# A change to a kernel

A Trainium2 kernel in raw Bass for eight cores. Each change is traced through the code before it is run; then its result is given, and at the end why.

## The inputs

From the reference program:

~~~python
kernel_name = 'mk_prb_d1_jaxref_1024_7dd415'
def setup_inputs(seed: int = 0):
    np.random.seed(seed)
    _w = jnp.asarray
    def _L0_attn_setup():
        import jax, jax.numpy as jnp
        from jax import lax
        import numpy as np
        import math
        EMBED_DIM = 1024
        NUM_HEADS = 16
        REDUCTION = 2
        key = jax.random.key(seed)
        ks = jax.random.split(key, 11)
        B, N, C = (2, 4096, EMBED_DIM)
        s = 1.0 / math.sqrt(C)
        return {'x': jax.random.normal(ks[0], (B, N, C), jnp.float32), 'q_w': jax.random.normal(ks[1], (C, C), jnp.float32) * s, 'q_b': jax.random.normal(ks[2], (C,), jnp.float32) * s, 'k_w': jax.random.normal(ks[3], (C, C), jnp.float32) * s, 'k_b': jax.random.normal(ks[4], (C,), jnp.float32) * s, 'v_w': jax.random.normal(ks[5], (C, C), jnp.float32) * s, 'v_b': jax.random.normal(ks[6], (C,), jnp.float32) * s, 'conv_w': jax.random.normal(ks[7], (C, 1, 3), jnp.float32) * 0.5, 'conv_b': jax.random.normal(ks[8], (C,), jnp.float32) * 0.1, 'out_w': jax.random.normal(ks[9], (C, C), jnp.float32) * s, 'out_b': jax.random.normal(ks[10], (C,), jnp.float32) * s}
    _L0_attn_in = _L0_attn_setup()
    def _L0_ffn_setup():
        import jax, jax.numpy as jnp
        import numpy as np
        EPS = 1e-08
        def _ternary_linear(x, w):
            alpha = jnp.mean(jnp.abs(w))
            w_t = jnp.sign(w) * (jnp.abs(w) > 0.5 * alpha).astype(w.dtype)
            w_q = w + jax.lax.stop_gradient(w_t - w)
            d = x.shape[-1]
            rms = jnp.sqrt(jnp.sum(x * x, axis=-1, keepdims=True)) / jnp.sqrt(jnp.asarray(d, x.dtype))
            x_norm = x / (rms + EPS)
            return jnp.einsum('bsd,fd->bsf', x_norm, w_q)
        key = jax.random.key(seed)
        k1, k2, k3 = jax.random.split(key, 3)
        d_model, d_ff = (1024, 4096)
        B, S = (4, 4096)
        x = jax.random.normal(k1, (B, S, d_model), dtype=jnp.float32)
        w_up = jax.random.normal(k2, (d_ff, d_model), dtype=jnp.float32) * 0.02
        w_down = jax.random.normal(k3, (d_model, d_ff), dtype=jnp.float32) * 0.02
        return {'x': x, 'w_up': w_up, 'w_down': w_down}
    _L0_ffn_in = _L0_ffn_setup()
    _d = {
        "L0_attn_x": _L0_attn_in["x"],
        "L0_attn_q_w": _L0_attn_in["q_w"],
        "L0_attn_q_b": _L0_attn_in["q_b"],
        "L0_attn_k_w": _L0_attn_in["k_w"],
        "L0_attn_k_b": _L0_attn_in["k_b"],
        "L0_attn_v_w": _L0_attn_in["v_w"],
        "L0_attn_v_b": _L0_attn_in["v_b"],
        "L0_attn_conv_w": _L0_attn_in["conv_w"],
        "L0_attn_conv_b": _L0_attn_in["conv_b"],
        "L0_attn_out_w": _L0_attn_in["out_w"],
        "L0_attn_out_b": _L0_attn_in["out_b"],
        "L0_ffn_w_up": _L0_ffn_in["w_up"],
        "L0_ffn_w_down": _L0_ffn_in["w_down"],
    }
    _x0 = _d["L0_attn_x"]
    _d["L0_attn_x"] = jax.random.normal(jax.random.fold_in(jax.random.key(seed), 1), (2, 8192, 1024), dtype=_x0.dtype)
    del _x0
    return _d
~~~

## The kernel

This version passes the check below. Parts that the changes do not touch are left out, as marked.

~~~python
import numpy as np
import ml_dtypes
from contextlib import ExitStack
import concourse.bass as bass
import concourse.mybir as mybir
from concourse.bass_utils import run_bass_kernel_spmd
F32 = mybir.dt.float32
BF16 = mybir.dt.bfloat16
AF = mybir.ActivationFunctionType
ALU = mybir.AluOpType
AX = mybir.AxisListType
S, NQ, D, H, F = 8192, 2048, 1024, 16, 4096
CKV, QTS = 512, 512
G = D // 128
FG = F // 128
KV = S // 2
KVG = KV // 128
NCH = KV // CKV
NQT = NQ // QTS
QSUB = QTS // 128
DH = D // H
SCALE = 1.0 / float(np.sqrt(DH))
NB = 4
NJC = S // (128 * NB)
NJO = NQ // (128 * NB)
NLN = NJC + NJO
CS = 2 * CKV
CW = CS + 128
NJ = CKV // 128
VROW = H * 65
WA = 2048
WT = 1024
NALPHA = 32
NTERN = 64
NBLK = G * NQT
def w_tile(w, width, it):
    rows, cols = w.shape
    if cols >= width:
        r, c = divmod(it, cols // width)
        return (w[r * 128:(r + 1) * 128, c * width:(c + 1) * width],
                [[width, 128], [1, width]])
    rpt = 128 * (width // cols)
    return (w[it * rpt:(it + 1) * rpt, :].rearrange("(a p) c -> p a c", p=128),
            [[width, 128], [cols, rpt // 128], [1, cols]])
def wait_all(eng, pairs):
    for s, v in pairs:
        eng.wait_ge(s, v)
def alpha_after(i):
    return range(min(NALPHA, 2 * i), min(NALPHA, 2 * (i + 1)))
def build_nc():
    nc = bass.Bass("TRN2", target_bir_lowering=False)
    def din(name, shape):
        return nc.dram_tensor(name, shape, F32, kind="ExternalInput")
# ... lines 54 to 62 left out
    y = nc.dram_tensor("y", [NQ, D], F32, kind="ExternalOutput")
    ident_in = nc.dram_tensor("ident", [128, 128], BF16, kind="ExternalInput")
    xn_fm_sc = nc.dram_tensor("xn_fm_sc", [D, S], BF16)
    xn_own_fm_sc = nc.dram_tensor("xn_own_fm_sc", [D, NQ], BF16)
    r1_sc = nc.dram_tensor("r1_sc", [NQ, 1], F32)
    wq_bf = nc.dram_tensor("wq_bf", [D, D], BF16)
    wk_bf = nc.dram_tensor("wk_bf", [D, D], BF16)
    wv_bf = nc.dram_tensor("wv_bf", [D, D], BF16)
    wo_bf = nc.dram_tensor("wo_bf", [D, D], BF16)
    kt_sc = nc.dram_tensor("kt_sc", [D, KV], BF16)
    vp_sc = nc.dram_tensor("vp_sc", [KV, VROW], BF16)
    wup_t_sc = nc.dram_tensor("wup_t_sc", [F, D], BF16)
    wdn_t_sc = nc.dram_tensor("wdn_t_sc", [D, F], BF16)
    wupT_sc = nc.dram_tensor("wupT_sc", [D, F], BF16)
    wdnT_sc = nc.dram_tensor("wdnT_sc", [F, D], BF16)
    es = ExitStack()
    def sb(name, shape, dt, scope=es):
        return scope.enter_context(nc.sbuf_tensor(name, shape, dt))
    def sem(name):
        return es.enter_context(nc.semaphore(name))
    def sems(name, n):
        return [sem(f"{name}{i}") for i in range(n)]
    qb_sb = sb("qb_sb", [128, G], F32)
    kb_sb = sb("kb_sb", [128, G], F32)
    vb_sb = sb("vb_sb", [128, G], F32)
    cb_sb = sb("cb_sb", [128, G], F32)
    cw_sb = sb("cw_sb", [128, 3 * G], F32)
    ones_bf = sb("ones_bf", [128, 1], BF16)
    ones_row_f = sb("ones_row_f", [1, 128], F32)
    ones_row_b = sb("ones_row_b", [1, 128], BF16)
    ob_row = sb("ob_row", [1, D], F32)
    obc = sb("obc", [128, D], F32)
    den = sb("den", [1, 1024], F32)
    rec = sb("rec", [1, 1024], F32)
    recb = sb("recb", [1, 1024], BF16)
# ... lines 98 to 107 left out
    absb = [sb(f"absb{i}", [128, WA], BF16, scope_w) for i in range(3)]
# ... lines 109 to 117 left out
    scope_kv = ExitStack()
    kwT = sb("kwT", [128, G * D], BF16, scope_kv)
    vwT = sb("vwT", [128, G * D], BF16, scope_kv)
    xnc = [sb(f"xnc{i}", [128, G * CW], BF16, scope_kv) for i in range(2)]
    xdT = [sb(f"xdT{i}", [128, G * CKV], BF16, scope_kv) for i in range(2)]
    cacc = [sb(f"cacc{i}", [128, CKV], F32, scope_kv) for i in range(2)]
    ktb = [sb(f"ktb{i}", [128, CKV], BF16, scope_kv) for i in range(2)]
    vpb = [sb(f"vpb{i}", [128, VROW], BF16, scope_kv) for i in range(2)]
    scope_kv.close()
    scope_w.close()
    attnT = sb("attnT", [128, G * NQ], BF16)
    scope_q = ExitStack()
    qTall = sb("qTall", [128, G * NQ], BF16, scope_q)
    scope_qp = ExitStack()
    qwT = sb("qwT", [128, G * D], BF16, scope_qp)
    xnT = sb("xnT", [128, G * QTS], BF16, scope_qp)
    scope_qp.close()
    scope_at = ExitStack()
    tmpn = sb("tmpn", [64, 1024], F32, scope_at)
    PTW = [sb(f"PTW{i}", [128, 1024], BF16, scope_at) for i in range(2)]
    rawb = sb("rawb", [65, 1024], F32, scope_at)
    bcsb = sb("bcsb", [64, 1024], F32, scope_at)
    ktg = [sb(f"ktg{i}", [128, KV], BF16, scope_at) for i in range(2)]
    vg = [sb(f"vg{i}", [128, KVG * 130], BF16, scope_at) for i in range(2)]
    twb = [sb(f"twb{i}", [128, WT], F32, scope_at) for i in range(2)]
    tb = [sb(f"tb{i}", [128, WT], BF16, scope_at) for i in range(2)]
    tbf = [sb(f"tbf{i}", [128, WT], BF16, scope_at) for i in range(2)]
    rtb = [sb(f"rtb{i}", [128, WT], BF16, scope_at) for i in range(2)]
    scope_at.close()
    scope_q.close()
# ... lines 148 to 151 left out
    h2s = [sb(f"h2s{i}", [128, QTS], BF16) for i in range(4)]
# ... lines 153 to 155 left out
    pW3 = es.enter_context(nc.psum_tensor("pw3", [128, 1024], F32))
    pG, pH = pW3[:, 0:512], pW3[:, 512:1024]
    pAL = [pG, pH]
    scope_t = ExitStack()
    pT = [scope_t.enter_context(nc.psum_tensor(f"pt{i}", [128, 1024], BF16))
          for i in range(2)]
    scope_t.close()
    pW = [es.enter_context(nc.psum_tensor(f"pw{i}", [128, 1024], F32))
          for i in range(3)] + [pW3]
    ps = [pW[i // 2][:, (i % 2) * 512:(i % 2) * 512 + 512] for i in range(8)]
    pE, pF = ps[4], ps[5]
    d_cast, d_small = sem("d_cast"), sem("d_small")
    v_const, p_obc, v_obc = sem("v_const"), sem("p_obc"), sem("v_obc")
    d_x, d_wa = sems("d_x", 3), sems("d_wa", 2)
    v_stat, v_aggr, a_ln, a_rs, v_nmr = (sem(n) for n in ("v_stat", "v_aggr", "a_ln", "a_rs", "v_nmr"))
    a_sq, v_r1, d_r1 = sem("a_sq"), sem("v_r1"), sem("d_r1")
    a_norm, p_tp, v_fm = sem("a_norm"), sem("p_tp"), sem("v_fm")
    d_fm = sems("d_fm", 2)
    a_abs, p_al, v_al = sem("a_abs"), sem("p_al"), sem("v_al")
    d_kvw, v_zp, v_conv = sem("d_kvw"), sem("v_zp"), sem("v_conv")
    d_xnc, d_kt, d_vp = sems("d_xnc", 2), sems("d_kt", 2), sems("d_vp", 2)
    p_k, v_k, p_v, v_v = sem("p_k"), sem("v_k"), sem("p_v"), sem("v_v")
    v_half, p_thr, v_thr = sem("v_half"), sem("p_thr"), sem("v_thr")
    d_qw, p_q, a_q = sem("d_qw"), sem("p_q"), sem("a_q")
    d_xq = sems("d_xq", 2)
    d_kv = sems("d_kv", 2)
    p_qk, a_e, p_av = sem("p_qk"), sem("a_e"), sem("p_av")
    v_raw, v_den, p_bc, v_bc, v_rcp, v_num, v_att = (
        sem(n) for n in ("v_raw", "v_den", "p_bc", "v_bc", "v_rcp", "v_num", "v_att"))
    d_tl, d_ts, d_rl, d_rs = sems("d_tl", 2), sems("d_ts", 2), sems("d_rl", 2), sems("d_rs", 2)
    v_cmp, v_tern = sem("v_cmp"), sem("v_tern")
    d_fw, d_r1r, p_b1, v_b1 = sem("d_fw"), sem("d_r1r"), sem("p_b1"), sem("v_b1")
    d_xf = sems("d_xf", 2)
    v_xn, p_up, a_g, v_h2, p_h2 = (sem(n) for n in ("v_xn", "p_up", "a_g", "v_h2", "p_h2"))
    a_l2, a_e2, v_s2, v_q2, v_rb, p_b2, v_b2 = (
        sem(n) for n in ("a_l2", "a_e2", "v_s2", "v_q2", "v_rb", "p_b2", "v_b2"))
    d_wd, d_res, d_y = sems("d_wd", 2), sems("d_res", 2), sems("d_y", 2)
    g_hs, p_dn, v_ob, v_y = sem("g_hs"), sem("p_dn"), sem("v_ob"), sem("v_y")
    SMALL = (4 * G + G + 2) * 16
    def n_slot(n, slot, of=2):
        return (n - slot + of - 1) // of
    ln_end = [(a_norm, NLN), (p_tp, NLN * NB), (v_fm, NLN * NB), (a_abs, NALPHA), (p_al, NALPHA),
              (v_al, 2), (d_fm[0], 16 * NLN // 2), (d_fm[1], 16 * NLN // 2), (d_r1, 16 * NJO)]
    kv_end = [(v_conv, 3 * G * NCH), (p_v, 8 * NCH), (v_v, 8 * NCH), (v_k, 8 * NCH),
              (d_kt[0], 16 * 4 * NCH), (d_kt[1], 16 * 4 * NCH),
              (d_vp[0], 16 * 2 * NCH), (d_vp[1], 16 * 2 * NCH), (v_thr, 6)]
    q_end = [(p_q, 8 * NQT), (a_q, 8 * NQT)]
    at_end = [(p_av, NBLK * KVG), (v_att, 2 * NBLK), (p_bc, NBLK),
              (d_rs[0], 16 * 32), (d_rs[1], 16 * 32)]
    def ln_src(i):
        return (x_ctx, xn_fm_sc, i * NB * 128) if i < NJC else (x_own, xn_own_fm_sc, (i - NJC) * NB * 128)
    w_pair = (w_up, w_down)
    def sp_program(e):
        for vec, t in ((q_b, qb_sb), (k_b, kb_sb), (v_b, vb_sb), (conv_b, cb_sb)):
# ... lines 210 to 216 left out
        for i in range(NLN):
# ... lines 218 to 223 left out
            for j in alpha_after(i):
                if j >= 2:
                    e.wait_ge(a_abs, j - 1)
                src_w, ap = w_tile(w_pair[j // 16], WA, j % 16)
                e.dma_start(out=bass.AP(wbuf[j % 2], 0, ap), in_=src_w).then_inc(d_wa[j % 2], 16)
        wait_all(e, ln_end)
        e.wait_ge(d_cast, 64)
        for wsc, t in ((wk_bf, kwT), (wv_bf, vwT)):
            for g in range(G):
                e.dma_start(out=t[:, g * D:(g + 1) * D], in_=wsc[0:D, g * 128:(g + 1) * 128],
                            transpose=True).then_inc(d_kvw, 16)
        for c in range(NCH):
            if c == 0:
                e.wait_ge(v_zp, 1)
                e.dma_start(out=bass.AP(xnc[0], 128, [[G * CW, 128], [CW, G], [1, CS]]),
                            in_=xn_fm_sc[0:D, 0:CS].rearrange("(g p) c -> p g c", p=128)
# ... lines 240 to 248 left out
        for g in range(G):
            e.dma_start(out=qwT[:, g * D:(g + 1) * D], in_=wq_bf[0:D, g * 128:(g + 1) * 128],
                        transpose=True).then_inc(d_qw, 16)
        for qt in range(NQT):
            if qt >= 1:
# ... lines 254 to 257 left out
        wait_all(e, q_end)
        for g in range(G):
            if g >= 2:
                e.wait_ge(p_av, (g - 1) * NQT * KVG)
            e.dma_start(out=ktg[g % 2][:, :], in_=kt_sc[g * 128:(g + 1) * 128, :]).then_inc(d_kv[g % 2], 16)
            e.dma_start(out=vg[g % 2][:, :],
                        in_=bass.AP(vp_sc, 2 * g * 65, [[VROW, 128], [128 * VROW, KVG], [1, 130]])
                        ).then_inc(d_kv[g % 2], 16)
            for qt in range(NQT):
                for j in range((g * NQT + qt) * 4, (g * NQT + qt) * 4 + 4):
                    b = j % 2
                    if j < NTERN:
                        if j >= 2:
                            e.wait_ge(d_ts[b], 16 * (j // 2))
                        src_w, ap = w_tile(w_pair[j // 32], WT, j % 32)
                        e.dma_start(out=bass.AP(twb[b], 0, ap), in_=src_w).then_inc(d_tl[b], 16)
                    else:
                        r = j - NTERN
# ... lines 276 to 281 left out
                        else:
                            src_t = wdn_t_sc[0:WT, (r - 32) * 128:(r - 31) * 128]
                        e.dma_start(out=rtb[b][:, :], in_=src_t, transpose=True).then_inc(d_rl[b], 16)
        wait_all(e, at_end)
        for g in range(G):
            e.dma_start(out=wupT[:, g * F:(g + 1) * F],
                        in_=wupT_sc[g * 128:(g + 1) * 128, 0:F]).then_inc(d_fw, 16)
            e.dma_start(out=owT[:, g * D:(g + 1) * D], in_=wo_bf[0:D, g * 128:(g + 1) * 128],
                        transpose=True).then_inc(d_fw, 16)
        for qt in range(NQT):
            q0 = qt * QTS
# ... lines 293 to 350 left out
        for qt in range(NQT):
# ... lines 352 to 361 left out
    def act_program(s):
        s.wait_ge(v_const, 1)
        for i in range(NLN):
            b = i % 3
            s.wait_ge(v_aggr, NB * (i + 1))
            s.activation(lnt[b][:, 0:NB], mv[b][:, 1:2 * NB:2], AF.Ln,
                         bias=epsln[:, 0:1], scale=1.0).then_inc(a_ln, 1)
            s.wait_ge(a_ln, i + 1)
            s.activation(lnt[b][:, NB:2 * NB], lnt[b][:, 0:NB], AF.Exp,
                         bias=0.0, scale=-0.5).then_inc(a_rs, 1)
            if i >= NJC:
                if i >= NJC + 3:
                    s.wait_ge(d_r1, 16 * (i - NJC - 2))
                s.activation(sqt[b][:, 0:NB], mv[b][:, 1:2 * NB:2], AF.Sqrt).then_inc(a_sq, 1)
            for sub in range(NB):
# ... lines 377 to 380 left out
                ins = s.activation(nbuf[b][:, sub * D:(sub + 1) * D], xbuf[b][:, sub * D:(sub + 1) * D],
                                   AF.Identity, bias=lnt[b][:, 2 * NB + sub:2 * NB + sub + 1],
                                   scale=lnt[b][:, NB + sub:NB + sub + 1])
            ins.then_inc(a_norm, 1)
            for j in alpha_after(i):
                s.wait_ge(d_wa[j % 2], 16 * (j // 2 + 1))
                if j >= 3:
                    s.wait_ge(p_al, j - 2)
                s.activation(absb[j % 3][:, :], wbuf[j % 2][:, :], AF.Abs).then_inc(a_abs, 1)
        wait_all(s, kv_end)
        for n in range(NQT * G):
            qt, og = divmod(n, G)
            s.wait_ge(p_q, n + 1)
            s.activation(qTall[:, og * NQ + qt * QTS:og * NQ + (qt + 1) * QTS], ps[og % 4][:, 0:QTS],
                         AF.Identity, bias=qb_sb[:, og:og + 1], scale=1.0).then_inc(a_q, 1)
        wait_all(s, q_end)
        for n in range(NBLK * KVG):
            s.wait_ge(p_qk, n + 1)
            if n >= 2:
                s.wait_ge(p_av, n - 1)
            s.activation(PTW[n % 2][:, :], pW[n % 2][:, :], AF.Exp, bias=0.0, scale=SCALE).then_inc(a_e, 1)
        wait_all(s, at_end)
        for qt in range(NQT):
            for fc in range(FG):
                n = qt * FG + fc
                s.wait_ge(p_up, n + 1)
                if qt >= 1 and fc == 0:
# ... lines 408 to 410 left out
            s.wait_ge(p_h2, FG * (qt + 1))
            s.activation(den[0:1, 0:QTS], pG[0:1, 0:QTS], AF.Ln, bias=0.0, scale=1.0).then_inc(a_l2, 1)
            s.wait_ge(a_l2, qt + 1)
            s.activation(den[0:1, 512:512 + QTS], den[0:1, 0:QTS], AF.Exp,
                         bias=0.0, scale=0.5).then_inc(a_e2, 1)
    def dve_program(v):
        v.memset(ones_bf[:, :], 1.0)
        v.memset(ones_row_f[:, :], 1.0)
        v.memset(ones_row_b[:, :], 1.0)
        v.memset(epsln[:, :], 1e-5).then_inc(v_const, 1)
        v.wait_ge(p_obc, 1)
        v.tensor_copy(obc[:, 0:512], pG[:, 0:512])
        v.wait_ge(p_obc, 2)
        v.tensor_copy(obc[:, 512:1024], pH[:, 0:512]).then_inc(v_obc, 1)
        def alpha_sum(j):
            if j % 16 == 15:
                wi = j // 16
                v.wait_ge(p_al, j + 1)
                v.reduce_sum(asum_p[wi][0:1, 0:1], pAL[wi][0:1, 0:512], axis=AX.X).then_inc(v_al, 1)
        for i in range(NLN):
            b = i % 3
# ... lines 432 to 443 left out
            v.scalar_tensor_tensor(lnt[b][:, 2 * NB:3 * NB], mv[b][:, 0:2 * NB:2], -1.0,
                                   lnt[b][:, NB:2 * NB], ALU.mult, ALU.mult).then_inc(v_nmr, 1)
            if i >= NJC:
                o = i - NJC
# ... lines 448 to 450 left out
                v.tensor_scalar(sqt[b][:, NB:2 * NB], sqt[b][:, NB:2 * NB], 1e-8, None,
                                ALU.add).then_inc(v_r1, 1)
                v.wait_ge(v_r1, 3 * o + 2)
                v.reciprocal(sqt[b][:, 2 * NB:3 * NB], sqt[b][:, NB:2 * NB]).then_inc(v_r1, 1)
            for sub in range(NB):
                n = i * NB + sub
# ... lines 457 to 461 left out
            for j in alpha_after(i):
                if j >= 2:
                    alpha_sum(j - 2)
        alpha_sum(NALPHA - 2)
        alpha_sum(NALPHA - 1)
        wait_all(v, ln_end)
        v.memset(bass.AP(xnc[0], 0, [[G * CW, 128], [CW, G], [1, 128]]), 0.0)
        v.memset(bass.AP(vpb[0], 64, [[VROW, 128], [65, H], [1, 1]]), 1.0)
        v.memset(bass.AP(vpb[1], 64, [[VROW, 128], [65, H], [1, 1]]), 1.0).then_inc(v_zp, 1)
        def conv(c):
            b = c % 2
            v.wait_ge(d_small, SMALL)
            v.wait_ge(d_xnc[b], 16 * (c // 2 + 1))
            if c >= 2:
                v.wait_ge(p_v, 8 * (c - 1))
            if c == 0:
                v.wait_ge(v_zp, 1)
            for g in range(G):
                n = 3 * (c * G + g)
                def tap(off):
                    return bass.AP(xnc[b], g * CW + off, [[G * CW, 128], [2, CKV]])
                if n >= 1:
                    v.wait_ge(v_conv, n)
                v.tensor_scalar(cacc[b][:, :], tap(127), cw_sb[:, g * 3:g * 3 + 1],
                                cb_sb[:, g:g + 1], ALU.mult, ALU.add).then_inc(v_conv, 1)
                v.wait_ge(v_conv, n + 1)
                v.scalar_tensor_tensor(cacc[1 - b][:, :], tap(128), cw_sb[:, g * 3 + 1:g * 3 + 2],
                                       cacc[b][:, :], ALU.mult, ALU.add).then_inc(v_conv, 1)
                v.wait_ge(v_conv, n + 2)
                v.scalar_tensor_tensor(xdT[b][:, g * CKV:(g + 1) * CKV], tap(129),
                                       cw_sb[:, g * 3 + 2:g * 3 + 3], cacc[1 - b][:, :],
                                       ALU.mult, ALU.add).then_inc(v_conv, 1)
        def kv_out(c):
            for og in range(G):
# ... lines 496 to 499 left out
                v.tensor_scalar(ktb[og % 2][:, :], ps[og][:, 0:CKV], kb_sb[:, og:og + 1],
                                None, ALU.add).then_inc(v_k, 1)
            for jg in range(NJ):
                for half in range(2):
                    kvg = c * NJ + jg
                    v.wait_ge(p_v, c * 8 + jg * 2 + half + 1)
                    if half == 0 and kvg >= 2:
                        v.wait_ge(d_vp[kvg % 2], 16 * (kvg // 2))
                    pb = ps[jg * 2 + half]
                    v.tensor_copy(bass.AP(vpb[kvg % 2], half * 8 * 65, [[VROW, 128], [65, 8], [1, 64]]),
                                  bass.AP(pb.tensor, pb.offset,
                                          [[pb.tensor.shape[1], 128], [64, 8], [1, 64]])).then_inc(v_v, 1)
        for c in range(NCH):
            conv(c)
            if c >= 1:
                kv_out(c - 1)
        kv_out(NCH - 1)
        for wi in range(2):
            v.wait_ge(v_al, wi + 1)
            if wi == 1:
                v.wait_ge(p_thr, 1)
            v.tensor_scalar(den[0:1, 0:1], asum_p[wi][0:1, 0:1], 0.5 / (F * D), None,
                            ALU.mult).then_inc(v_half, 1)
            v.wait_ge(p_thr, wi + 1)
            v.tensor_copy(thr_t[wi][:, :], pH[:, 0:1]).then_inc(v_thr, 1)
            v.wait_ge(v_thr, 3 * wi + 1)
            v.tensor_scalar(nthr_t[wi][:, :], thr_t[wi][:, :], -1.0, None, ALU.mult).then_inc(v_thr, 2)
        wait_all(v, kv_end)
        wait_all(v, q_end)
        def dual(x, p0, n):
            return bass.AP(x, p0 * x.shape[1], [[x.shape[1], n], [512, 2], [1, QTS]])
        def norm(blk):
            g, qt = divmod(blk, NQT)
            col = g * NQ + qt * QTS
            v.wait_ge(p_av, (blk + 1) * KVG)
            if blk >= 1:
                v.wait_ge(v_att, 2 * blk)
            v.tensor_copy(dual(rawb, 0, 65), dual(pW[2], 0, 65)).then_inc(v_raw, 1)
            v.wait_ge(v_raw, blk + 1)
            v.tensor_copy(dual(recb, 0, 1), dual(rawb, 64, 1)).then_inc(v_den, 1)
            v.wait_ge(p_bc, blk + 1)
            v.tensor_copy(dual(bcsb, 0, 64), dual(pW3, 0, 64)).then_inc(v_bc, 1)
            v.wait_ge(v_bc, blk + 1)
            v.reciprocal(dual(tmpn, 0, 64), dual(bcsb, 0, 64)).then_inc(v_rcp, 1)
            v.wait_ge(v_rcp, blk + 1)
            v.tensor_tensor(dual(bcsb, 0, 64), dual(rawb, 0, 64), dual(tmpn, 0, 64),
                            ALU.mult).then_inc(v_num, 1)
            v.wait_ge(v_num, blk + 1)
            v.tensor_scalar(attnT[0:64, col:col + QTS], bcsb[0:64, 0:QTS],
                            vb_sb[0:64, g:g + 1], None, ALU.add).then_inc(v_att, 1)
            v.tensor_scalar(attnT[64:128, col:col + QTS], bcsb[0:64, 512:512 + QTS],
                            vb_sb[64:128, g:g + 1], None, ALU.add).then_inc(v_att, 1)
        for blk in range(NBLK):
            if blk >= 1:
                norm(blk - 1)
            for j in range(blk * 4, min(NTERN, blk * 4 + 4)):
                b, wi = j % 2, j // 32
                v.wait_ge(d_tl[b], 16 * (j // 2 + 1))
# ... lines 558 to 564 left out
        norm(NBLK - 1)
        wait_all(v, at_end)
        for qt in range(NQT):
            v.wait_ge(p_b1, qt + 1)
            v.tensor_copy(bcf1a[:, qt * QTS:(qt + 1) * QTS], pH[:, 0:QTS]).then_inc(v_b1, 1)
        for qt in range(NQT):
            q0 = qt * QTS
            v.wait_ge(d_xf[qt % 2], 16 * (qt // 2 + 1))
            v.wait_ge(v_b1, NQT)
            for g in range(G):
                ins = v.tensor_mul(xnT7[:, g * QTS:(g + 1) * QTS], xnT7[:, g * QTS:(g + 1) * QTS],
                                   bcf1a[:, q0:q0 + QTS])
            ins.then_inc(v_xn, 1)
            for fc in range(FG):
                n = qt * FG + fc
# ... lines 580 to 587 left out
            v.wait_ge(v_s2, qt + 1)
            v.reciprocal(rec[0:1, 0:QTS], den[0:1, 0:QTS]).then_inc(v_q2, 1)
            v.wait_ge(v_q2, qt + 1)
            v.tensor_copy(recb[0:1, 0:QTS], rec[0:1, 0:QTS]).then_inc(v_rb, 1)
            v.wait_ge(p_b2, qt + 1)
            if qt >= 1:
                v.wait_ge(g_hs, FG * qt)
            v.tensor_copy(bcf[:, 0:QTS], pH[:, 0:QTS]).then_inc(v_b2, 1)
            for qs in range(QSUB):
                n, b = qt * QSUB + qs, qs % 2
# ... lines 598 to 607 left out
    def pe_program(t):
        t.wait_ge(d_small, SMALL)
        t.wait_ge(v_const, 1)
        t.matmul(pG[:, 0:512], ones_row_f[:, :], ob_row[0:1, 0:512], start=True, stop=True).then_inc(p_obc, 1)
        t.matmul(pH[:, 0:512], ones_row_f[:, :], ob_row[0:1, 512:1024], start=True, stop=True).then_inc(p_obc, 1)
        def alpha_mm(j):
            wi, it = divmod(j, 16)
            t.wait_ge(a_abs, j + 1)
            if j == 0:
                t.wait_ge(v_obc, 1)
            for k in range(WA // 512):
                ins = t.matmul(pAL[wi][0:1, 0:512], ones_bf[:, :], absb[j % 3][:, k * 512:(k + 1) * 512],
                               start=(it == 0 and k == 0), stop=(it == 15 and k == WA // 512 - 1))
            ins.then_inc(p_al, 1)
        for i in range(NLN):
            for sub in range(NB):
                n = i * NB + sub
                t.wait_ge(a_norm, i + 1)
                if n >= 2:
                    t.wait_ge(v_fm, n - 1)
                for g in range(G):
                    ins = t.transpose(pT[n % 2][:, g * 128:(g + 1) * 128],
                                      nbuf[i % 3][:, sub * D + g * 128:sub * D + (g + 1) * 128],
                                      ident_sb[:, :])
                ins.then_inc(p_tp, 1)
            for j in alpha_after(i):
                if j >= 2:
# ... lines 635 to 639 left out
        for c in range(NCH):
            b = c % 2
            t.wait_ge(v_conv, 3 * G * (c + 1))
            for og in range(G):
                if c >= 1:
                    t.wait_ge(v_v, (c - 1) * 8 + og + 1)
                for ic in range(G):
                    ins = t.matmul(ps[og][:, 0:CKV], kwT[:, ic * D + og * 128:ic * D + og * 128 + 128],
                                   xdT[b][:, ic * CKV:(ic + 1) * CKV], start=(ic == 0), stop=(ic == G - 1))
                ins.then_inc(p_k, 1)
            for jg in range(NJ):
                for half in range(2):
                    t.wait_ge(v_k, c * 8 + jg * 2 + half + 1)
                    for ic in range(G):
                        ins = t.matmul(ps[jg * 2 + half][:, 0:512],
                                       xdT[b][:, ic * CKV + jg * 128:ic * CKV + jg * 128 + 128],
                                       vwT[:, ic * D + half * 512:ic * D + half * 512 + 512],
                                       start=(ic == 0), stop=(ic == G - 1))
                    ins.then_inc(p_v, 1)
        t.wait_ge(v_v, 8 * NCH)
        for wi in range(2):
            t.wait_ge(v_half, wi + 1)
            if wi == 1:
                t.wait_ge(v_thr, 1)
            t.matmul(pH[:, 0:1], ones_row_f[:, :], den[0:1, 0:1], start=True, stop=True).then_inc(p_thr, 1)
        wait_all(t, kv_end)
        t.wait_ge(d_qw, 16 * G)
        for qt in range(NQT):
            t.wait_ge(d_xq[qt % 2], 16 * (qt // 2 + 1))
            for og in range(G):
                n = qt * G + og
                if n >= 4:
                    t.wait_ge(a_q, n - 3)
                for ic in range(G):
                    ins = t.matmul(ps[og % 4][:, 0:QTS], qwT[:, ic * D + og * 128:ic * D + og * 128 + 128],
                                   xnT[:, ic * QTS:(ic + 1) * QTS], start=(ic == 0), stop=(ic == G - 1))
                ins.then_inc(p_q, 1)
        t.wait_ge(a_q, 8 * NQT)
        def scores(blk, kc):
            n = blk * KVG + kc
            g, qt = divmod(blk, NQT)
            col = g * NQ + qt * QTS
            k_tile, q_tile = ktg[g % 2], qTall
            if kc == 0:
                t.wait_ge(d_kv[g % 2], 32 * (g // 2 + 1))
            if kc >= 2:
                t.wait_ge(a_e, n - 1)
            elif blk >= 1:
                t.wait_ge(a_e, blk * KVG)
            t.matmul(pW[kc % 2][:, 0:QTS], k_tile[0:64, kc * 128:(kc + 1) * 128],
                     q_tile[0:64, col:col + QTS], start=True, stop=True)
            t.matmul(pW[kc % 2][:, 512:512 + QTS], k_tile[64:128, kc * 128:(kc + 1) * 128],
                     q_tile[64:128, col:col + QTS], start=True, stop=True).then_inc(p_qk, 1)
        def values(blk, kc):
            n = blk * KVG + kc
            v_tile = vg[(blk // NQT) % 2]
            t.wait_ge(a_e, n + 1)
            if kc == 0 and blk >= 1:
                t.wait_ge(v_raw, blk)
            t.matmul(pE[0:65, 0:QTS], v_tile[:, kc * 130:kc * 130 + 65], PTW[kc % 2][:, 0:QTS],
                     start=(kc == 0), stop=(kc == KVG - 1))
            t.matmul(pF[0:65, 0:QTS], v_tile[:, kc * 130 + 65:kc * 130 + 130],
                     PTW[kc % 2][:, 512:512 + QTS],
                     start=(kc == 0), stop=(kc == KVG - 1)).then_inc(p_av, 1)
        def spread(blk):
            t.wait_ge(v_den, blk + 1)
            if blk >= 1:
                t.wait_ge(v_bc, blk)
            t.matmul(pG[0:64, 0:QTS], ones_row_b[0:1, 0:64], recb[0:1, 0:QTS], start=True, stop=True)
            t.matmul(pH[0:64, 0:QTS], ones_row_b[0:1, 0:64], recb[0:1, 512:512 + QTS],
                     start=True, stop=True).then_inc(p_bc, 1)
        for blk in range(NBLK):
            for kc in range(KVG):
                scores(blk, kc)
                if kc == 1 and blk >= 1:
                    spread(blk - 1)
                if kc >= 1:
                    values(blk, kc - 1)
            values(blk, KVG - 1)
        spread(NBLK - 1)
        wait_all(t, at_end)
        t.wait_ge(d_r1r, 16)
        for qt in range(NQT):
            if qt >= 1:
                t.wait_ge(v_b1, qt)
            t.matmul(pH[:, 0:QTS], ones_row_b[0:1, :], r1row[0:1, qt * QTS:(qt + 1) * QTS],
                     start=True, stop=True).then_inc(p_b1, 1)
        t.wait_ge(v_b1, NQT)
        t.wait_ge(d_fw, 16 * 2 * G)
        def square_sum(qt, fc):
            t.wait_ge(v_h2, qt * FG + fc + 1)
            if fc == 0 and qt >= 1:
                t.wait_ge(a_l2, qt)
            t.matmul(pG[0:1, 0:QTS], ones_bf[:, :], h2s[fc % 4][:, :],
                     start=(fc == 0), stop=(fc == FG - 1)).then_inc(p_h2, 1)
        for qt in range(NQT):
            q0 = qt * QTS
            t.wait_ge(v_xn, qt + 1)
            for fc in range(FG):
                n = qt * FG + fc
# ... lines 740 to 743 left out
                for dc in range(G):
                    ins = t.matmul(ps[fc % 4][:, 0:QTS], wupT[:, dc * F + fc * 128:dc * F + fc * 128 + 128],
                                   xnT7[:, dc * QTS:(dc + 1) * QTS], start=(dc == 0), stop=(dc == G - 1))
                ins.then_inc(p_up, 1)
                if fc >= 2:
                    square_sum(qt, fc - 2)
            square_sum(qt, FG - 2)
            square_sum(qt, FG - 1)
            t.wait_ge(v_rb, qt + 1)
            t.matmul(pH[:, 0:QTS], ones_row_b[0:1, :], recb[0:1, 0:QTS], start=True, stop=True).then_inc(p_b2, 1)
            t.wait_ge(v_b2, qt + 1)
            t.wait_ge(a_e2, qt + 1)
# ... lines 756 to 781 left out
def kernel(**inputs):
    x = np.ascontiguousarray(np.asarray(inputs["L0_attn_x"], dtype=np.float32))
    B = x.shape[0]
# ... lines 785 to 817 left out
~~~

## The check

Each version is built for the chip and then run in the instruction-level simulator with its race detector on. The run must end, and the outputs must be finite and agree with the reference within bounds. A version can fail by a data race, a semaphore race, a deadlock, NaN or inf, wrong values, a read of memory that it has not written, or a refusal by the build. The simulator fills memory that was never written with NaN and refuses most reads of bytes that still belong to an earlier tile.

## Change 1, to the kernel above

~~~diff
--- before.py
+++ after.py
@@ -27,9 +27,9 @@
 CS = 2 * CKV
 CW = CS + 128
 NJ = CKV // 128
-VROW = H * 65
 WA = 2048
 WT = 1024
+NPT = 4
 NALPHA = 32
 NTERN = 64
 NBLK = G * NQT
@@ -70,7 +70,7 @@
     wv_bf = nc.dram_tensor("wv_bf", [D, D], BF16)
     wo_bf = nc.dram_tensor("wo_bf", [D, D], BF16)
     kt_sc = nc.dram_tensor("kt_sc", [D, KV], BF16)
-    vp_sc = nc.dram_tensor("vp_sc", [KV, VROW], BF16)
+    vp_sc = nc.dram_tensor("vp_sc", [KV, D], BF16)
     wup_t_sc = nc.dram_tensor("wup_t_sc", [F, D], BF16)
     wdn_t_sc = nc.dram_tensor("wdn_t_sc", [D, F], BF16)
     wupT_sc = nc.dram_tensor("wupT_sc", [D, F], BF16)
@@ -87,7 +87,8 @@
     vb_sb = sb("vb_sb", [128, G], F32)
     cb_sb = sb("cb_sb", [128, G], F32)
     cw_sb = sb("cw_sb", [128, 3 * G], F32)
-    ones_bf = sb("ones_bf", [128, 1], BF16)
+    ones_bf = sb("ones_bf", [128, 32], BF16)
+    half_f = sb("half_f", [128, 128], F32)
     ones_row_f = sb("ones_row_f", [1, 128], F32)
     ones_row_b = sb("ones_row_b", [1, 128], BF16)
     ob_row = sb("ob_row", [1, D], F32)
@@ -122,7 +123,7 @@
     xdT = [sb(f"xdT{i}", [128, G * CKV], BF16, scope_kv) for i in range(2)]
     cacc = [sb(f"cacc{i}", [128, CKV], F32, scope_kv) for i in range(2)]
     ktb = [sb(f"ktb{i}", [128, CKV], BF16, scope_kv) for i in range(2)]
-    vpb = [sb(f"vpb{i}", [128, VROW], BF16, scope_kv) for i in range(2)]
+    vpb = [sb(f"vpb{i}", [128, D], BF16, scope_kv) for i in range(2)]
     scope_kv.close()
     scope_w.close()
     attnT = sb("attnT", [128, G * NQ], BF16)
@@ -133,12 +134,13 @@
     xnT = sb("xnT", [128, G * QTS], BF16, scope_qp)
     scope_qp.close()
     scope_at = ExitStack()
-    tmpn = sb("tmpn", [64, 1024], F32, scope_at)
-    PTW = [sb(f"PTW{i}", [128, 1024], BF16, scope_at) for i in range(2)]
-    rawb = sb("rawb", [65, 1024], F32, scope_at)
-    bcsb = sb("bcsb", [64, 1024], F32, scope_at)
+    PTW = [sb(f"PTW{i}", [128, 1024], BF16, scope_at) for i in range(NPT)]
+    rawb = sb("rawb", [128, QTS], F32, scope_at)
+    denb = sb("denb", [128, QTS], F32, scope_at)
+    recs = sb("recs", [128, QTS], F32, scope_at)
+    prod = sb("prod", [128, QTS], F32, scope_at)
     ktg = [sb(f"ktg{i}", [128, KV], BF16, scope_at) for i in range(2)]
-    vg = [sb(f"vg{i}", [128, KVG * 130], BF16, scope_at) for i in range(2)]
+    vg = [sb(f"vg{i}", [128, KVG * 128], BF16, scope_at) for i in range(2)]
     twb = [sb(f"twb{i}", [128, WT], F32, scope_at) for i in range(2)]
     tb = [sb(f"tb{i}", [128, WT], BF16, scope_at) for i in range(2)]
     tbf = [sb(f"tbf{i}", [128, WT], BF16, scope_at) for i in range(2)]
@@ -163,7 +165,7 @@
     pW = [es.enter_context(nc.psum_tensor(f"pw{i}", [128, 1024], F32))
           for i in range(3)] + [pW3]
     ps = [pW[i // 2][:, (i % 2) * 512:(i % 2) * 512 + 512] for i in range(8)]
-    pE, pF = ps[4], ps[5]
+    pNum, pDen, pSum = [ps[4], ps[5]], ps[6], ps[7]
     d_cast, d_small = sem("d_cast"), sem("d_small")
     v_const, p_obc, v_obc = sem("v_const"), sem("p_obc"), sem("v_obc")
     d_x, d_wa = sems("d_x", 3), sems("d_wa", 2)
@@ -179,9 +181,8 @@
     d_qw, p_q, a_q = sem("d_qw"), sem("p_q"), sem("a_q")
     d_xq = sems("d_xq", 2)
     d_kv = sems("d_kv", 2)
-    p_qk, a_e, p_av = sem("p_qk"), sem("a_e"), sem("p_av")
-    v_raw, v_den, p_bc, v_bc, v_rcp, v_num, v_att = (
-        sem(n) for n in ("v_raw", "v_den", "p_bc", "v_bc", "v_rcp", "v_num", "v_att"))
+    p_qk, a_e, p_av, p_den, p_sum = (sem(n) for n in ("p_qk", "a_e", "p_av", "p_den", "p_sum"))
+    v_raw, v_den, v_rcp, v_num, v_att = (sem(n) for n in ("v_raw", "v_den", "v_rcp", "v_num", "v_att"))
     d_tl, d_ts, d_rl, d_rs = sems("d_tl", 2), sems("d_ts", 2), sems("d_rl", 2), sems("d_rs", 2)
     v_cmp, v_tern = sem("v_cmp"), sem("v_tern")
     d_fw, d_r1r, p_b1, v_b1 = sem("d_fw"), sem("d_r1r"), sem("p_b1"), sem("v_b1")
@@ -200,7 +201,7 @@
               (d_kt[0], 16 * 4 * NCH), (d_kt[1], 16 * 4 * NCH),
               (d_vp[0], 16 * 2 * NCH), (d_vp[1], 16 * 2 * NCH), (v_thr, 6)]
     q_end = [(p_q, 8 * NQT), (a_q, 8 * NQT)]
-    at_end = [(p_av, NBLK * KVG), (v_att, 2 * NBLK), (p_bc, NBLK),
+    at_end = [(p_av, NBLK * KVG), (p_den, NBLK * KVG // 2), (v_att, NBLK), (p_sum, NBLK),
               (d_rs[0], 16 * 32), (d_rs[1], 16 * 32)]
     def ln_src(i):
         return (x_ctx, xn_fm_sc, i * NB * 128) if i < NJC else (x_own, xn_own_fm_sc, (i - NJC) * NB * 128)
@@ -261,7 +262,7 @@
                 e.wait_ge(p_av, (g - 1) * NQT * KVG)
             e.dma_start(out=ktg[g % 2][:, :], in_=kt_sc[g * 128:(g + 1) * 128, :]).then_inc(d_kv[g % 2], 16)
             e.dma_start(out=vg[g % 2][:, :],
-                        in_=bass.AP(vp_sc, 2 * g * 65, [[VROW, 128], [128 * VROW, KVG], [1, 130]])
+                        in_=bass.AP(vp_sc, g * 128, [[D, 128], [128 * D, KVG], [1, 128]])
                         ).then_inc(d_kv[g % 2], 16)
             for qt in range(NQT):
                 for j in range((g * NQT + qt) * 4, (g * NQT + qt) * 4 + 4):
@@ -396,9 +397,9 @@
         wait_all(s, q_end)
         for n in range(NBLK * KVG):
             s.wait_ge(p_qk, n + 1)
-            if n >= 2:
-                s.wait_ge(p_av, n - 1)
-            s.activation(PTW[n % 2][:, :], pW[n % 2][:, :], AF.Exp, bias=0.0, scale=SCALE).then_inc(a_e, 1)
+            if n >= NPT:
+                s.wait_ge(p_den, (n - NPT) // 2 + 1)
+            s.activation(PTW[n % NPT][:, :], pW[n % 2][:, :], AF.Exp, bias=0.0, scale=SCALE).then_inc(a_e, 1)
         wait_all(s, at_end)
         for qt in range(NQT):
             for fc in range(FG):
@@ -415,6 +416,9 @@
                          bias=0.0, scale=0.5).then_inc(a_e2, 1)
     def dve_program(v):
         v.memset(ones_bf[:, :], 1.0)
+        for lo, hi in ((0, 64), (64, 128)):
+            v.memset(half_f[lo:hi, lo:hi], 1.0 / 32.0)
+            v.memset(half_f[lo:hi, 64 - lo:128 - lo], 0.0)
         v.memset(ones_row_f[:, :], 1.0)
         v.memset(ones_row_b[:, :], 1.0)
         v.memset(epsln[:, :], 1e-5).then_inc(v_const, 1)
@@ -465,9 +469,7 @@
         alpha_sum(NALPHA - 2)
         alpha_sum(NALPHA - 1)
         wait_all(v, ln_end)
-        v.memset(bass.AP(xnc[0], 0, [[G * CW, 128], [CW, G], [1, 128]]), 0.0)
-        v.memset(bass.AP(vpb[0], 64, [[VROW, 128], [65, H], [1, 1]]), 1.0)
-        v.memset(bass.AP(vpb[1], 64, [[VROW, 128], [65, H], [1, 1]]), 1.0).then_inc(v_zp, 1)
+        v.memset(bass.AP(xnc[0], 0, [[G * CW, 128], [CW, G], [1, 128]]), 0.0).then_inc(v_zp, 1)
         def conv(c):
             b = c % 2
             v.wait_ge(d_small, SMALL)
@@ -505,10 +507,8 @@
                     v.wait_ge(p_v, c * 8 + jg * 2 + half + 1)
                     if half == 0 and kvg >= 2:
                         v.wait_ge(d_vp[kvg % 2], 16 * (kvg // 2))
-                    pb = ps[jg * 2 + half]
-                    v.tensor_copy(bass.AP(vpb[kvg % 2], half * 8 * 65, [[VROW, 128], [65, 8], [1, 64]]),
-                                  bass.AP(pb.tensor, pb.offset,
-                                          [[pb.tensor.shape[1], 128], [64, 8], [1, 64]])).then_inc(v_v, 1)
+                    v.tensor_copy(vpb[kvg % 2][:, half * 512:(half + 1) * 512],
+                                  ps[jg * 2 + half][:, 0:512]).then_inc(v_v, 1)
         for c in range(NCH):
             conv(c)
             if c >= 1:
@@ -526,29 +526,27 @@
             v.tensor_scalar(nthr_t[wi][:, :], thr_t[wi][:, :], -1.0, None, ALU.mult).then_inc(v_thr, 2)
         wait_all(v, kv_end)
         wait_all(v, q_end)
-        def dual(x, p0, n):
-            return bass.AP(x, p0 * x.shape[1], [[x.shape[1], n], [512, 2], [1, QTS]])
         def norm(blk):
             g, qt = divmod(blk, NQT)
             col = g * NQ + qt * QTS
             v.wait_ge(p_av, (blk + 1) * KVG)
             if blk >= 1:
-                v.wait_ge(v_att, 2 * blk)
-            v.tensor_copy(dual(rawb, 0, 65), dual(pW[2], 0, 65)).then_inc(v_raw, 1)
+                v.wait_ge(v_num, blk)
+            v.tensor_copy(rawb[:, :], pNum[blk % 2][:, 0:QTS]).then_inc(v_raw, 1)
+            v.wait_ge(p_den, (blk + 1) * KVG // 2)
+            if blk >= 1:
+                v.wait_ge(p_sum, blk)
+            v.tensor_copy(denb[:, :], pDen[:, 0:QTS]).then_inc(v_den, 1)
+            v.wait_ge(p_sum, blk + 1)
+            v.reciprocal(recs[:, :], pSum[:, 0:QTS]).then_inc(v_rcp, 1)
+            v.wait_ge(v_rcp, blk + 1)
             v.wait_ge(v_raw, blk + 1)
-            v.tensor_copy(dual(recb, 0, 1), dual(rawb, 64, 1)).then_inc(v_den, 1)
-            v.wait_ge(p_bc, blk + 1)
-            v.tensor_copy(dual(bcsb, 0, 64), dual(pW3, 0, 64)).then_inc(v_bc, 1)
-            v.wait_ge(v_bc, blk + 1)
-            v.reciprocal(dual(tmpn, 0, 64), dual(bcsb, 0, 64)).then_inc(v_rcp, 1)
-            v.wait_ge(v_rcp, blk + 1)
-            v.tensor_tensor(dual(bcsb, 0, 64), dual(rawb, 0, 64), dual(tmpn, 0, 64),
-                            ALU.mult).then_inc(v_num, 1)
+            if blk >= 1:
+                v.wait_ge(v_att, blk)
+            v.tensor_tensor(prod[:, :], rawb[:, :], recs[:, :], ALU.mult).then_inc(v_num, 1)
             v.wait_ge(v_num, blk + 1)
-            v.tensor_scalar(attnT[0:64, col:col + QTS], bcsb[0:64, 0:QTS],
-                            vb_sb[0:64, g:g + 1], None, ALU.add).then_inc(v_att, 1)
-            v.tensor_scalar(attnT[64:128, col:col + QTS], bcsb[0:64, 512:512 + QTS],
-                            vb_sb[64:128, g:g + 1], None, ALU.add).then_inc(v_att, 1)
+            v.tensor_scalar(attnT[:, col:col + QTS], prod[:, :], vb_sb[:, g:g + 1], None,
+                            ALU.add).then_inc(v_att, 1)
         for blk in range(NBLK):
             if blk >= 1:
                 norm(blk - 1)
@@ -616,7 +614,7 @@
             if j == 0:
                 t.wait_ge(v_obc, 1)
             for k in range(WA // 512):
-                ins = t.matmul(pAL[wi][0:1, 0:512], ones_bf[:, :], absb[j % 3][:, k * 512:(k + 1) * 512],
+                ins = t.matmul(pAL[wi][0:1, 0:512], ones_bf[:, 0:1], absb[j % 3][:, k * 512:(k + 1) * 512],
                                start=(it == 0 and k == 0), stop=(it == 15 and k == WA // 512 - 1))
             ins.then_inc(p_al, 1)
         for i in range(NLN):
@@ -675,47 +673,55 @@
                                    xnT[:, ic * QTS:(ic + 1) * QTS], start=(ic == 0), stop=(ic == G - 1))
                 ins.then_inc(p_q, 1)
         t.wait_ge(a_q, 8 * NQT)
-        def scores(blk, kc):
-            n = blk * KVG + kc
+        def scores(n):
+            blk, kc = divmod(n, KVG)
             g, qt = divmod(blk, NQT)
             col = g * NQ + qt * QTS
-            k_tile, q_tile = ktg[g % 2], qTall
-            if kc == 0:
+            k_tile = ktg[g % 2]
+            if kc == 0 and qt == 0:
                 t.wait_ge(d_kv[g % 2], 32 * (g // 2 + 1))
-            if kc >= 2:
+            if n >= 2:
                 t.wait_ge(a_e, n - 1)
-            elif blk >= 1:
-                t.wait_ge(a_e, blk * KVG)
-            t.matmul(pW[kc % 2][:, 0:QTS], k_tile[0:64, kc * 128:(kc + 1) * 128],
-                     q_tile[0:64, col:col + QTS], start=True, stop=True)
-            t.matmul(pW[kc % 2][:, 512:512 + QTS], k_tile[64:128, kc * 128:(kc + 1) * 128],
-                     q_tile[64:128, col:col + QTS], start=True, stop=True).then_inc(p_qk, 1)
-        def values(blk, kc):
-            n = blk * KVG + kc
+            t.matmul(pW[n % 2][:, 0:QTS], k_tile[0:64, kc * 128:(kc + 1) * 128],
+                     qTall[0:64, col:col + QTS], start=True, stop=True)
+            t.matmul(pW[n % 2][:, 512:512 + QTS], k_tile[64:128, kc * 128:(kc + 1) * 128],
+                     qTall[64:128, col:col + QTS], start=True, stop=True).then_inc(p_qk, 1)
+        def values(n):
+            blk, kc = divmod(n, KVG)
             v_tile = vg[(blk // NQT) % 2]
             t.wait_ge(a_e, n + 1)
-            if kc == 0 and blk >= 1:
-                t.wait_ge(v_raw, blk)
-            t.matmul(pE[0:65, 0:QTS], v_tile[:, kc * 130:kc * 130 + 65], PTW[kc % 2][:, 0:QTS],
-                     start=(kc == 0), stop=(kc == KVG - 1))
-            t.matmul(pF[0:65, 0:QTS], v_tile[:, kc * 130 + 65:kc * 130 + 130],
-                     PTW[kc % 2][:, 512:512 + QTS],
+            if kc == 0 and blk >= 2:
+                t.wait_ge(v_raw, blk - 1)
+            t.matmul(pNum[blk % 2][0:64, 0:QTS], v_tile[:, kc * 128:kc * 128 + 64],
+                     PTW[n % NPT][:, 0:QTS], start=(kc == 0), stop=(kc == KVG - 1))
+            t.matmul(pNum[blk % 2][64:128, 0:QTS], v_tile[:, kc * 128 + 64:kc * 128 + 128],
+                     PTW[n % NPT][:, 512:512 + QTS],
                      start=(kc == 0), stop=(kc == KVG - 1)).then_inc(p_av, 1)
+        def exp_sums(n):
+            blk, kc = divmod(n, KVG)
+            if kc == 1 and blk >= 1:
+                t.wait_ge(v_den, blk)
+            for quad in range(4):
+                m, hd = n - 1 + quad % 2, quad // 2
+                ins = t.matmul(pDen[quad * 32:quad * 32 + 32, 0:QTS], ones_bf[:, :],
+                               PTW[m % NPT][:, hd * 512:hd * 512 + QTS],
+                               start=(kc == 1), stop=(kc == KVG - 1))
+            ins.then_inc(p_den, 1)
         def spread(blk):
             t.wait_ge(v_den, blk + 1)
             if blk >= 1:
-                t.wait_ge(v_bc, blk)
-            t.matmul(pG[0:64, 0:QTS], ones_row_b[0:1, 0:64], recb[0:1, 0:QTS], start=True, stop=True)
-            t.matmul(pH[0:64, 0:QTS], ones_row_b[0:1, 0:64], recb[0:1, 512:512 + QTS],
-                     start=True, stop=True).then_inc(p_bc, 1)
-        for blk in range(NBLK):
-            for kc in range(KVG):
-                scores(blk, kc)
-                if kc == 1 and blk >= 1:
-                    spread(blk - 1)
-                if kc >= 1:
-                    values(blk, kc - 1)
-            values(blk, KVG - 1)
+                t.wait_ge(v_rcp, blk)
+            t.matmul(pSum[:, 0:QTS], half_f[:, :], denb[:, :], start=True, stop=True).then_inc(p_sum, 1)
+        scores(0)
+        scores(1)
+        for n in range(NBLK * KVG):
+            if n + 2 < NBLK * KVG:
+                scores(n + 2)
+            values(n)
+            if n % 2 == 1:
+                exp_sums(n)
+            if n % KVG == 2 and n > KVG:
+                spread(n // KVG - 1)
         spread(NBLK - 1)
         wait_all(t, at_end)
         t.wait_ge(d_r1r, 16)
@@ -730,7 +736,7 @@
             t.wait_ge(v_h2, qt * FG + fc + 1)
             if fc == 0 and qt >= 1:
                 t.wait_ge(a_l2, qt)
-            t.matmul(pG[0:1, 0:QTS], ones_bf[:, :], h2s[fc % 4][:, :],
+            t.matmul(pG[0:1, 0:QTS], ones_bf[:, 0:1], h2s[fc % 4][:, :],
                      start=(fc == 0), stop=(fc == FG - 1)).then_inc(p_h2, 1)
         for qt in range(NQT):
             q0 = qt * QTS
~~~

### Trace

**1. Hunks in order.**
- `VROW` goes and `NPT = 4` arrives.
- `vp_sc` becomes [KV, D] and each `vpb` [128, D].
- `ones_bf` widens to 32 columns; `half_f` [128,128] F32 is new.
- `tmpn` and `bcsb` go. `PTW` has 4 slots, `rawb` is [128,512], `denb`, `recs` and `prod` are new, and `vg` holds 128 columns per chunk.
- `pE`/`pF` become `pNum` = ps[4], ps[5]; `pDen` = ps[6]; `pSum` = ps[7].
- `p_bc` and `v_bc` go; `p_den` and `p_sum` come. `at_end` changes, with `v_att` now NBLK.
- SP: the `vg` source pattern. ACT: the PTW wait. DVE: memsets, V copy, `norm`. PE: `scores`, `values`, `exp_sums`, `spread`, loop order, and `ones_bf[:, 0:1]` twice.

**2. V layout.** The copy writes `vpb[kvg % 2][:, half * 512:(half + 1) * 512]` from a full 512-column bank, so both halves fill all 1024 columns and no ones column is needed. The load is `bass.AP(vp_sc, g * 128, [[D, 128], [128 * D, KVG], [1, 128]])`: partition p, chunk kc, reads row kc*128+p, columns g*128 to g*128+127, which are heads 2g and 2g+1. It covers 32*128 = 4096 elements per partition, the width of `vg`. At g=7 the last column is 1023, inside the row. The store from `vpb` to `vp_sc` is in a left-out part and stays open. `v_zp` still reaches 1, now on the `xnc[0]` memset, and `v_v` still counts 8 per chunk.

**3. SBUF.** Attention scope before: 4096 + 4096 + 4096 + 4096 = 16384 for tmpn, two PTW, rawb and bcsb; after: 8192 + 4*2048 = 16384. `vg` falls by 256 bytes in all. Persistent growth is 512 + 62 bytes. Some allocations are left out, so the total cannot be formed; the growth is small.

**4. Are the new matmul outputs legal?** `values` writes M=64 at partitions 0 and 64; `exp_sums` writes M=32 at 0, 32, 64 and 96. The Trainium skill's TensorE page allows an output to start at 0/32/64/96, and its start selects the column tile. Contraction is 128 in all of them, so only column tiles differ, and row tiles do not. Each N is 512, one bank.

Does one group's start flag wipe another's partial sum? The PSUM page of the Trainium skill states that the clear covers the bank on the quadrants written. In `pNum` head 0 owns quadrants 0-1 and head 1 owns 2-3. In `pDen` each of the four groups owns one quadrant, starting at kc=1 and running to kc=31. No group clears another's bits.

**5. Denominator arithmetic.** For n=1: quad 0 takes m=0, head 0; quad 1 takes m=1, head 0; quads 2 and 3 take head 1. After kc=31, partitions 0-31 each hold head 0's even-chunk sum, 32-63 its odd-chunk sum, and 64-127 likewise for head 1. `half_f` has 1/32 in [0:64,0:64] and [64:128,64:128]; the zero memsets hit columns 64:128 for lo=0 and 0:64 for lo=64. All 128×128 entries are therefore written. `pSum` rows 0-63 = (32·even + 32·odd)/32, the whole sum of head 0; rows 64-127 give head 1. This lines up with `rawb`, whose lower 64 rows are head 0. The bias `vb_sb[:, g:g + 1]` matches the same 128 channels.

**6. PTW reuse with the dropped `p_av` wait.** Exp n overwrites the slot of n-4 after `p_den >= (n - NPT) // 2 + 1`.
- n=4 and n=5 need 1, given by `exp_sums(1)`. That call reads slots 0 and 1 and stands after `values(0)` and `values(1)`.
- n=6 needs 2, from `exp_sums(3)`.
- n=1023 needs 510, from `exp_sums(1019)`, the pair 1018/1019.

Matmuls complete in program order on TensorE by the skill, so the increment on the fourth one covers the earlier reads, those of `values` included. The dropped wait is replaced.

**7. Score banks.** `scores(n)` writes pW[n%2] after `a_e >= n - 1`, that is exp n-2 done. Block parity is safe because KVG=32 is even and indices are now global. Block start for a new g waits `32 * (g // 2 + 1)` on `d_kv`; blocks qt 1-3 reuse the same tile. SP overwrites it for g only after `p_av >= (g-1)*128`, when every value and score of group g-2 is complete.

**8. Can PE and ACT lock?** PE runs scores 0 and 1; n=0: scores 2 needs a_e 1; n=1: scores 3 needs a_e 2, then exp_sums(1). n=2: scores 4 needs a_e 3; exps 0-3 need no `p_den`. n=3: scores 5 and values(3) need a_e 2+2=4, then exp_sums(3) frees exp 6. Later, exp n needs the pair ended at or before n-3, while PE at step n-3 needs at most a_e n-2. No cycle.

**9. Scores run two ahead into the next group: does SP depend back?** Near the end of block 3, PE waits for group 1's load. SP first issues j=12..15; j=15 waits for the store of j=13, which follows DVE's `norm(2)`. `norm(2)` needs `spread(2)`, issued at step 2 of block 3, long before. Lines of the later rtb branch and the pool program are left out; nothing printed reverses this.

**10. `norm` against PE.** For blk=0: copy pNum[0] after p_av 32; copy pDen after p_den 16; then `p_sum >= 1`. PE in block 1: `exp_sums(33)` waits v_den 1, and `spread(0)` comes at n=34. v_den precedes DVE's p_sum wait, so both move. Middle, blk=5: values of block 5 wait v_raw 4 (norms 0-3), freeing pNum[1]; spread(5) waits v_rcp 5, freeing pSum. Last: `spread(31)` follows the loop and needs v_den 32; DVE reaches it in `norm(31)`. DVE copies pNum[blk%2] while PE fills the other bank, so no bank is shared.

**11. SBUF hazards inside `norm`.** `rawb` and `recs` are rewritten after v_num blk; `denb` after p_sum blk; `prod` after v_att blk. Reads: `recs` after v_rcp blk+1, `rawb` after v_raw blk+1, `prod` after v_num blk+1. The reciprocal has one PSUM input; the multiply's two SBUF inputs both start at partition 0.

**12. Phase edges.** `pSum` is pH, last used for thresholds; `kv_end` includes `v_thr` 6 and PE waits for it. ACT waits `q_end` before writing `PTW` over old scopes; DVE waits `kv_end` and `q_end`. At the end `v_att` 32 and `p_sum` 32 are reached exactly, `p_den` 512 too. The FFN then writes pG and pH after every reader finished. `half_f` is set before `v_const`'s increment on DVE's in-order queue, and PE waits for that.

**13. Old names.** `dual`, `VROW`, `pE`, `v_bc` and `p_bc` no longer appear in printed code. Both one-row uses of `ones_bf` now take `[:, 0:1]`. Left-out lines cannot be checked for them.

**14. Weighing.** No fault was met. The riskiest access is exp n overwriting `PTW[n % NPT]` without a `p_av` wait; `s.wait_ge(p_den, (n - NPT) // 2 + 1)` together with in-order matmul completion closes it. The residue is the output at partition 96 in the builder and the unseen lines. The forecast is a pass.

Verdict before the run: it passes the check (chance of passing: 85 in 100).

### Result

The version passed the check. It also gave the right result on a Trainium2 chip.

## Why change 1 passed

A near version failed with a data race:

~~~text
RaceCondition: Single-core race (core 0)
WRITE(half_f) without proper synchronization with prior op WRITE(half_f) which is DVE instruction #2, but this WRITE is only synchronized with DVE instructions through #0.
Prior Instruction I-1521 : DVE Memset out=[dt.float32@half_f_set:[[128, 128], [1, 128]]] mode=Const constant=0 
Current Instruction I-1522 : DVE Memset out=[dt.float32@half_f_set:[[128, 64], [1, 64]]] mode=Const constant=1023410176 
~~~

From that version to this one:

~~~diff
--- before.py
+++ after.py
@@ -417,7 +417,7 @@
     def dve_program(v):
         v.memset(ones_bf[:, :], 1.0)
-        v.memset(half_f[:, :], 0.0)
-        v.memset(half_f[0:64, 0:64], 1.0 / 32.0)
-        v.memset(half_f[64:128, 64:128], 1.0 / 32.0)
+        for lo, hi in ((0, 64), (64, 128)):
+            v.memset(half_f[lo:hi, lo:hi], 1.0 / 32.0)
+            v.memset(half_f[lo:hi, 64 - lo:128 - lo], 0.0)
         v.memset(ones_row_f[:, :], 1.0)
         v.memset(ones_row_b[:, :], 1.0)
~~~

The place where this change could most easily have broken is the filling of `half_f`. In the near version `v.memset(half_f[:, :], 0.0)` is followed on the same engine by `v.memset(half_f[0:64, 0:64], 1.0 / 32.0)`, with no wait between them. The message names exactly this pair: I-1521 writes [128, 128] with constant 0, and I-1522 writes 64 by 64 with 1023410176, the fp32 bits of 1/32. The corner block for 64:128 overlaps the zero fill in the same way; it is likely a second race, but the message does not name it.

The deciding rule comes from the message: Vector program order alone does not order two writes to the same bytes. The Trainium skill's Vector page agrees for a read after a write, warning that the drain does not make it safe; it measures no write after write.

Here the loop writes four disjoint blocks. For lo=0, rows 0:64 get 1/32 in columns 0:64 and 0 in 64:128. For lo=64, rows 64:128 get 1/32 in 64:128 and 0 in 0:64. Every entry is written once, so no order among the four matters. The matmul in `spread` reads them after PE's `t.wait_ge(v_const, 1)`, whose increment sits on a later memset. Whether the near version goes wrong on a chip was not run.

The trace in hindsight. The forecast was right. Step 5 decided the place where the near version broke, though only in part: it listed the blocks as "[0:64,0:64] and [64:128,64:128]" for 1/32 and the rest for zero, and concluded that all entries are written. It did not ask whether any entry is written twice, which is the question the near version fails. Step 12 took the memsets as done from "DVE's in-order queue"; the pass in the simulator settles it for the checker. Steps 2, 9 and 13 leaned on left-out lines, and the pass settles their doubts, as it does step 14's about the output at partition 96.

To carry over. When a change adds a constant tile built from several memsets on the Vector engine, check that their regions are disjoint, or that a wait or an explicit drain stands between any two that overlap.
